# A change to a kernel

A Trainium2 kernel in raw Bass. Each change is traced through the code before it is run; then its result is given, and at the end why.

## The inputs

From the reference program:

~~~python
kernel_name = 'mk_flamingo_gated_d2_seqx_r4_b6da94'
~~~

The reference program's inputs, by name, type and shape:

~~~text
x: float32 [4, 512, 512]
ctx_2048: float32 [4, 512, 512]
mask_BxSxS2_ff0: float32 [4, 512, 512]
g_xattn: float32 [2]
g_ffn: float32 [2]
L0_ffn_w_r: float32 [512]
L0_ffn_b_r: float32 []
L0_ffn_w1: float32 [512, 2048]
L0_ffn_b1: float32 [2048]
L0_ffn_w2: float32 [2048, 512]
L0_ffn_b2: float32 [512]
L1_xattn_wq: float32 [512, 512]
L1_xattn_bq: float32 [512]
L1_xattn_wk: float32 [512, 512]
L1_xattn_bk: float32 [512]
L1_xattn_wv: float32 [512, 512]
L1_xattn_bv: float32 [512]
L1_xattn_wo: float32 [512, 512]
L1_xattn_bo: float32 [512]
L1_ffn_W1: float32 [2048, 512]
L1_ffn_W2: float32 [512, 2048]
~~~

## The kernel

This version passes the check below. Parts that the changes do not touch are left out, as marked.

~~~python
from contextlib import ExitStack
import concourse.bass as bass
from concourse import mybir
F32 = mybir.dt.float32
BF16 = mybir.dt.bfloat16
I32 = mybir.dt.int32
I16 = mybir.dt.int16
F32R = mybir.dt.float32r
FP8 = mybir.dt.float8e4
ALU = mybir.AluOpType
ACT = mybir.ActivationFunctionType
AX = mybir.AxisListType
P = 128
# ... lines 14 to 65 left out
):
    with ExitStack() as ctx:
        sh = Shared()
        C = x.shape[2]
# ... lines 70 to 78 left out
        sh.psum = [ctx.enter_context(nc.psum_tensor(f"psum{i}", [P, 512], F32)) for i in range(8)]
# ... lines 80 to 91 left out
def layer0(nc, sh, x, ctx_in, g_xattn, g_ffn, w_r, b_r, w1, b1, w2, b2, wq, wk, wv, wo, bw1, bw2):
    B, S, C = x.shape
    DF = w1.shape[1]
    T = S // P
# ... lines 96 to 102 left out
    ident, ident_b, ones, gates, psum, psum_b = sh.ident, sh.ident_b, sh.ones, sh.gates, sh.psum, sh.psum_b
    gate_x0, gate_f0 = gates[:, 0:1], gates[:, 2:3]
    with ExitStack() as ctx:
# ... lines 106 to 130 left out
        earlier = sb("earlier", [P, T, S], BF16)
# ... lines 132 to 257 left out
        with nc.Block() as block:
# ... lines 259 to 363 left out
            def _(act):
# ... lines 365 to 376 left out
                def sigmoid(b, n):
# ... lines 378 to 380 left out
                    act.copy(sig_hi[:, n, :], sig[:, n, :]).then_inc(sig_hi_ready, 1)
                def spread_scores(b, bank):
                    act.wait_ge(score_psum, b + 1)
                    act.copy(score_row[min(b, 1)][:, :], bank[:, :]).then_inc(score_row_ready, 1)
                def cross_attend(b, more):
                    sigmoid(b, 0)
                    for c in range(CT_):
                        act.wait_ge(ctxT_psum, b * CT_ + c + 1)
                        act.copy(ctxT_hi[:, c, :], psum[4 + c][:, :]).then_inc(ctxT_hi_ready, 1)
# ... lines 390 to 393 left out
                    if more:
                        centred_highs(b + 1)
                        context_highs(b + 1)
                    for k in range(b, CT_ if b == B - 2 else min(b + 1, B - 2)):
                        act.wait_ge(w1_loaded, k * 16 + 16)
                        act.copy(w1_hi[:, k, :], w1_raw[:, k, :]).then_inc(w1_hi_ready, 1)
# ... lines 400 to 408 left out
                def selected_highs(b):
                    for i in range(2):
                        act.wait_ge(xsel_psum, 2 * b + i + 1)
                        act.copy(xselT_hi[b % 2][:, 2 * i:2 * i + 2, :], sel_bank(2 * b + i)[:, :]).then_inc(xsel_hi_ready, 1)
# ... lines 413 to 441 left out
                def weights(slot):
# ... lines 443 to 455 left out
                    if 1 <= m <= 8:
                        if second:
                            turned_chunk(m - 1, 1)
                        elif m == 8:
# ... lines 460 to 486 left out
            def _(pe):
# ... lines 488 to 492 left out
                def cross_attend(b, more):
# ... lines 494 to 603 left out
            def _(dve):
# ... lines 605 to 668 left out
                def cross_attend(b, more):
                    if more:
# ... lines 671 to 682 left out
                    if more:
# ... lines 684 to 688 left out
                    if more:
# ... lines 690 to 697 left out
                    if more:
# ... lines 699 to 730 left out
                def feed_forward(b, more):
                    if more:
# ... lines 733 to 774 left out
def layer1(nc, sh, ctx_in, mask, bq, bk, bv, bo, out):
    B, S, C = ctx_in.shape
    DF = sh.bw1T.shape[2]
    T = S // P
# ... lines 779 to 781 left out
    HEADS = 16
    HD = C // HEADS
    HPG = P // HD
    GROUPS = HEADS // HPG
    UNITS = GROUPS * HPG * T
    Q_SCALE = float(HD) ** -0.5
    ident, ident_b, ones, psum, psum_b, psum_i = sh.ident, sh.ident_b, sh.ones, sh.psum, sh.psum_b, sh.psum_i
    gate_x1, gate_f1 = sh.gates[:, 1:2], sh.gates[:, 3:4]
    with ExitStack() as ctx:
# ... lines 791 to 803 left out
        attnT = sb("attnT", [P, 2, 256])
# ... lines 805 to 836 left out
        held = sb("held", [P, 16])
# ... lines 838 to 848 left out
        neg_max = sb("neg_max", [P, UNITS])
# ... lines 850 to 855 left out
        probsT = at("probsT", [P, 2, HPG, T, 2 * P], F32, arena)
# ... lines 857 to 879 left out
        wv_in, wq_in, wo_in, wk_in = [at(f"w_in2{i}", [P, CT_, C], F32, q4_at + 8 * K * i) for i in range(4)]
        w_whole = at("w_whole2", [P, 2, CT_, C], BF16, q4_at + 40 * K)
        bias_cols_loaded = sem("bias_cols_loaded")
        bias_rows_loaded = sem("bias_rows_loaded")
        bq_ready = sem("bq_ready")
        chain1 = sem("chain1")
        linear_psum = sem("linear_psum")
        linear_act_ready = sem("linear_act_ready")
        linear_dve_ready = sem("linear_dve_ready")
        x_loaded = sem("x_loaded2")
        c_loaded = sem("c_loaded2")
        m_loaded = sem("m_loaded")
        chain2 = sem("chain2")
        ctxT_psum = sem("ctxT_psum2")
        ctxT_ready = sem("ctxT_ready2")
        k_psum = sem("k_psum")
        k_hi_ready = sem("k_hi_ready")
        k_lo_ready = sem("k_lo_ready")
        k_stacked = sem("k_stacked")
        first_k_stacked = sem("first_k_stacked")
        first_q_stacked = [sem("first_q_stacked_0"), sem("first_q_stacked_1")]
        v_psum = sem("v_psum")
        v_ready = sem("v_ready")
        qx_ready = sem("qx_ready")
        sx_ready = sem("sx_ready")
        sxrow_psum = sem("sxrow_psum")
        sxrow_ready = sem("sxrow_ready")
        qxT_psum = sem("qxT_psum")
        qxT_ready = sem("qxT_ready")
        q_psum = sem("q_psum")
        q_scaled = sem("q_scaled")
        q_hi_ready = sem("q_hi_ready")
        q_lo_ready = sem("q_lo_ready")
        q_stacked = [sem("q_stacked_0"), sem("q_stacked_1")]
        x_used = sem("x_used")
        rstd_q_ready = sem("rstd_q_ready")
        xnq_ready = sem("xnq_ready")
        inv_q_ready = sem("inv_q_ready")
        xnq_rounding = sem("xnq_rounding")
        out_scaled = sem("out_scaled")
        x3_ready = sem("x3_ready")
        score_psum = sem("score_psum2")
        masked_ready = sem("masked_ready")
        probs_ready = sem("probs_ready")
        pT_psum = sem("pT_psum")
        pT_ready = [sem("pT_ready_even"), sem("pT_ready_odd")]
        av_psum = sem("av_psum")
        av_ready = sem("av_ready")
        o_psum = sem("o_psum")
        o_ready = sem("o_ready")
        out_psum = sem("out_psum")
        h_psum = sem("h_psum2")
        h_ready = sem("h_ready2")
        hq_ready = sem("hq_ready")
        hqT_psum = sem("hqT_psum")
        hqT_act_ready = sem("hqT_act_ready")
        hqT_dve_ready = sem("hqT_dve_ready")
        h_inv_ready = sem("h_inv_ready")
        h_rounding = sem("h_rounding")
# ... lines 939 to 954 stand in the diff
            hg, i = divmod(s - LAG - UH - delay - UH + 1, UH)
            return hg if 0 <= hg < HG and i == 0 else None
        def unit(u):
            hg, i = divmod(u, UH)
            return hg, i // 2, 2 * (hg % 2) + i % 2
        LN_LINKS = 2 * T + 3 + 3 * NEWTON_STEPS
        FIRST_LINKS = LN_LINKS + T + 3
        Q_LINKS = LN_LINKS + 2
        CHAIN2 = Q_LINKS + HG + 3 + 1 + LN_LINKS + T + 4 + 4 * T + FQ - 1
        def layer_norm(dve, link, src):
            layer_norm_stats(dve, link, src, stats)
            layer_norm_root(dve, link, stats, mv, var, rstd, nr_a, nr_b)
        with nc.Block() as block:
            @block.gpsimd
            def _(pool):
                def batch(b):
                    for t in range(T):
                        pool.wait_ge(out_scaled, b * T + t + 1)
                        pool.tensor_tensor(xres[:, t, :], xres[:, t, :], xn[:, t, :], ALU.add).then_inc(x3_ready, 1)
                for c, stacked in enumerate(first_q_stacked):
                    pool.wait_ge(q_hi_ready, c + 1)
                    pool.wait_ge(q_lo_ready, c + 1)
                    for g, part in enumerate((q_hi0, q_hi0, q_lo0, q_lo0)):
                        for r in range(HPG):
                            pool.dma_start(q4[HD * g:HD * (g + 1), c * HPG + r, :].bitcast(F32),
                                           part[c][HD * r:HD * (r + 1), :].bitcast(F32)).then_inc(stacked, 16)
                for b in range(B):
                    batch(b)
            @block.sync
            def _(sp):
                def load_context(b, c_in):
                    sp.dma_start(c_in[:, :, :], rows(ctx_in, b)).then_inc(c_loaded, 16)
                def stack_keys(b):
                    sp.wait_ge(k_hi_ready, b * CT_ + CT_)
                    sp.wait_ge(k_lo_ready, b * CT_ + CT_)
                    for g, part in enumerate((k_hi, k_lo, k_hi, k_lo)):
                        for r in range(HPG):
                            sp.dma_start(k4[HD * g:HD * (g + 1), r::HPG, :].bitcast(F32),
                                         part[HD * r:HD * (r + 1), :, :].bitcast(F32)).then_inc(k_stacked, 16)
                def stack_queries(b, q_hi, q_lo):
                    for half in range(2):
                        sp.wait_ge(q_hi_ready, b * CT_ + 2 * half + 2)
                        sp.wait_ge(q_lo_ready, b * CT_ + 2 * half + 2)
                        for g, part in enumerate((q_hi, q_hi, q_lo, q_lo)):
                            for r in range(HPG):
                                heads = slice(2 * half * HPG + r, 2 * (half + 1) * HPG, HPG)
                                sp.dma_start(q4[HD * g:HD * (g + 1), heads, :].bitcast(F32),
                                             part[HD * r:HD * (r + 1), 2 * half:2 * half + 2, :].bitcast(F32)
                                             ).then_inc(q_stacked[half], 16)
                load_context(0, c_in0)
                sp.wait_ge(sh.x2_stored[0], 32)
                sp.dma_start(x_in[:, :, :], tiles(sh.x_mid[0])).then_inc(x_loaded, 16)
                sp.dma_start(bq_col[:, :], bq.rearrange("(c p) -> p c", p=P),
                             allow_slow_non_contiguous=True).then_inc(bias_cols_loaded, 16)
                sp.dma_start(bk_col[:, :], bk.rearrange("(c p) -> p c", p=P),
                             allow_slow_non_contiguous=True).then_inc(bias_cols_loaded, 16)
                sp.dma_start(bv_row[:, :], bv.partition_broadcast(P)).then_inc(bias_rows_loaded, 16)
                sp.dma_start(bo_row[:, :], bo.partition_broadcast(P)).then_inc(bias_rows_loaded, 16)
                for stored in sh.x2_stored:
# ... lines 1014 to 1017 left out
                for g, part in enumerate((k_hi0, k_lo0, k_hi0, k_lo0)):
                    for r in range(HPG):
                        sp.dma_start(k4[HD * g:HD * (g + 1), r, :].bitcast(F32),
                                     part[0][HD * r:HD * (r + 1), :].bitcast(F32)).then_inc(first_k_stacked, 16)
                sp.wait_ge(k_hi_ready, CT_)
                sp.wait_ge(k_lo_ready, CT_)
                for g, part in enumerate((k_hi_rest, k_lo_rest, k_hi_rest, k_lo_rest)):
                    for r in range(HPG):
                        sp.dma_start(k4[HD * g:HD * (g + 1), HPG + r::HPG, :].bitcast(F32),
                                     part[HD * r:HD * (r + 1), :, :].bitcast(F32)).then_inc(k_stacked, 16)
# ... lines 1028 to 1030 left out
                for g, part in enumerate((q_hi_last, q_hi_last, q_lo_rest, q_lo_rest)):
                    for r in range(HPG):
                        sp.dma_start(q4[HD * g:HD * (g + 1), 2 * HPG + r::HPG, :].bitcast(F32),
                                     part[HD * r:HD * (r + 1), :, :].bitcast(F32)).then_inc(q_stacked[1], 16)
                for b in range(B - 1):
                    sp.wait_ge(x_used, b * T + T)
                    load_context(b + 1, c_in)
                    sp.wait_ge(ctxT_psum, (b + 2) * CT_)
                    sp.dma_start(x_in[:, :, :], tiles(sh.x_mid[b + 1])).then_inc(x_loaded, 16)
                    stack_keys(b + 1)
                    stack_queries(b + 1, q_hi, q_lo)
                    for half in range(2):
                        sp.wait_ge(q_stacked[half], (b + 1 + half) * 16 * STACKS)
                    sp.dma_start(m_in[:, :, :], rows(mask, b + 1)).then_inc(m_loaded, 16)
                    sp.wait_ge(x_done, b * T + T + 1)
                    sp.dma_start(rows(out, b), xres[:, :, :]).then_inc(out_stored, 16)
                sp.wait_ge(x_done, B * T + 1)
                sp.dma_start(rows(out, B - 1), xres[:, :, :]).then_inc(out_stored, 16)
                sp.wait_ge(out_stored, 16 * B + 1)
            @block.scalar
            def _(act):
                for c in range(CT_):
                    act.wait_ge(linear_psum, c + 1)
                    act.copy(wqT[:, c, :], psum_b[c][:, 0:C]).then_inc(linear_act_ready, 1)
                for c in range(CT_):
                    act.wait_ge(linear_psum, 2 * CT_ + c + 1)
                    act.copy(wkT[:, c, :], psum[c][:, :]).then_inc(linear_act_ready, 1)
                act.wait_ge(linear_psum, 4 * CT_ + 1)
                act.copy(swo_row[:, :], psum[0][:, :]).then_inc(linear_act_ready, 1)
                def turned_context(b):
                    for c in range(CT_):
                        act.wait_ge(ctxT_psum, b * CT_ + c + 1)
                        act.copy(ctxT[:, c, :], psum[CONTEXT_BANKS[c]][:, :]).then_inc(ctxT_ready, 1)
                def key_highs(b, tiles, k_hi=by_tile(k_hi)):
                    for c in tiles:
                        act.wait_ge(k_psum, b * CT_ + c + 1)
                        act.activation(k_hi[c], psum[4 + c][:, :], ACT.Identity,
                                       bias=bk_col[:, c:c + 1]).then_inc(k_hi_ready, 1)
                def turned_rows(n, qxT=qxT):
                    for i in range(2):
                        act.wait_ge(qxT_psum, 2 * n + i + 1)
                        act.activation(qxT[:, 2 * i:2 * i + 2, :], psum_i[i][:, :], ACT.Identity,
                                       bias=low_col[:, 0:1]).then_inc(qxT_ready, 1)
                def query_scales(b):
                    act.wait_ge(sxrow_psum, b + 1)
                    act.copy(sx_row[:, :], psum[3][:, :]).then_inc(sxrow_ready, 1)
                def normed_queries(b):
                    act.wait_ge(rstd_q_ready, b + 1)
                    for t in range(T):
                        act.activation(xnq[:, t, :], x_in[:, t, :], ACT.Identity, scale=rstd_q[:, t:t + 1],
                                       bias=shift_q[:, t:t + 1]).then_inc(xnq_ready, 1)
                def rounded_queries(b):
                    act.wait_ge(inv_q_ready, b + 1)
                    for t in range(T):
                        act.activation(xnq[:, t, :], xnq[:, t, :], ACT.Identity, scale=inv_q[:, t:t + 1],
                                       bias=turn_col[:, 0:1]).then_inc(xnq_rounding, 1)
                def query_highs(b, q_hi):
                    for c in range(CT_):
                        act.wait_ge(q_scaled, b * CT_ + c + 1)
                        act.activation(q_hi[c], xn[:, c, :], ACT.Identity,
                                       bias=bq_col[:, c:c + 1]).then_inc(q_hi_ready, 1)
                def attend(b, more):
                    for s in range(STEPS):
                        if more and s == UNITS + LAG + 1:
                            turned_context(b + 1)
                        u = s - LAG
                        if 0 <= u < UNITS and u % 2 == 1:
                            hg, r, nt = unit(u)
                            if hg == 1:
                                act.wait_ge(k_stacked, b * 16 * STACKS + 16 * STACKS)
                                act.wait_ge(q_stacked[1], b * 16 * STACKS + 16 * STACKS)
                            if hg >= 2:
                                act.wait_ge(av_psum, b * HG + hg - 1)
                            act.wait_ge(pT_psum, b * UNITS + u + 1)
                            act.copy(probsT[:, (hg + 1) % 2, r, :, (nt % 2) * P:(nt % 2) * P + P],
                                     turn_bank(u)[:, :].rearrange("p (l n) -> p l n", l=T)).then_inc(pT_ready[1], 1)
                        if s < UNITS:
                            u = s
                            hg, r, nt = unit(u)
                            h = (hg // 2) * HPG + r
                            act.wait_ge(masked_ready, b * UNITS + u + 1)
                            if u >= 4:
                                act.wait_ge(pT_psum, b * UNITS + u - 3)
# ... lines 1114 to 1123 stand in the diff
                        if t == 3 and f == 0:
                            act.wait_ge(hqT_psum, b * T * 2 + 2)
                        act.activation(hact[:, t % 3, 512 * f:512 * f + 512], psum[2 + f][:, :], ACT.Silu,
                                       scale=h_unit[:, t:t + 1]).then_inc(h_ready, 1)
                def round_hidden(b, t):
                    act.wait_ge(h_inv_ready, b + 1)
                    act.activation(hact[:, t % 3, :], hact[:, t % 3, :], ACT.Identity, scale=h_inv[:, t:t + 1],
                                   bias=turn_col[:, 0:1]).then_inc(h_rounding, 1)
                def hidden_turned(b, t, banks):
                    for i in banks:
                        act.wait_ge(hqT_psum, (b * T + t) * 2 + i + 1)
                        act.activation(hqT[:, t % 2, 8 * i:8 * i + 8, :], psum_i[i][:, :], ACT.Identity,
                                       bias=low_col[:, 0:1]).then_inc(hqT_act_ready, 1)
                def batch(b, more):
                    attend(b, more)
                    if more:
                        key_highs(b + 1, range(2))
                    turned_rows(3 * b + 1)
                    if more:
                        normed_queries(b)
                        key_highs(b + 1, range(2, CT_))
                        rounded_queries(b)
                        query_scales(b + 1)
                        turned_rows(3 * b + 2, qxqT)
                        turned_rows(3 * b + 3)
                        query_highs(b + 1, by_tile(q_hi))
                        act.wait_ge(k_stacked, (b + 2) * 16 * STACKS)
                    else:
                        turned_rows(3 * b + 2)
                    hidden(b, 0)
                    hidden(b, 1)
                    hidden(b, 2)
                    hidden_turned(b, 0, range(2))
                    hidden(b, 3)
                    hidden_turned(b, 1, range(2))
                    round_hidden(b, 2)
                    hidden_turned(b, 2, range(1))
                    hidden_turned(b, 3, range(1))
                turned_context(0)
                act.wait_ge(bias_cols_loaded, 32)
                act.mul(bq_col[:, :], bq_col[:, :], Q_SCALE).then_inc(bq_ready, 1)
                key_highs(0, range(CT_), k_hi0)
                query_scales(0)
                turned_rows(0)
                act.wait_ge(bq_ready, 1)
                query_highs(0, q_hi0)
                for b in range(B - 1):
                    batch(b, True)
                batch(B - 1, False)
            @block.tensor
            def _(pe):
                for i in range(2):
                    for c in range(CT_):
                        for t in range(CT_):
                            mm = pe.transpose(psum_b[4 * i + c][:, t * P:(t + 1) * P], w_whole[:, i, t, c * P:(c + 1) * P],
                                              ident_b[:, :])
                        mm.then_inc(linear_psum, 1)
                for i, (w, ready) in enumerate(((wk_in, linear_act_ready), (wv_in, linear_dve_ready))):
                    for c in range(CT_):
# ... lines 1183 to 1197 left out
                def context(b, c_in):
                    pe.wait_ge(c_loaded, b * 16 + 16)
                    for c in range(CT_):
                        for t in range(T):
                            mm = pe.transpose(psum[CONTEXT_BANKS[c]][:, t * P:(t + 1) * P], c_in[:, t, c * P:(c + 1) * P],
                                              ident[:, :])
                        mm.then_inc(ctxT_psum, 1)
                def keys(b, tiles):
                    pe.wait_ge(ctxT_ready, b * CT_ + CT_)
                    for o in tiles:
                        for c in range(CT_):
                            mm = pe.matmul(psum[4 + o][:, :], wkT[:, c, o * P:(o + 1) * P], ctxT[:, c, :],
                                           start=(c == 0), stop=(c == CT_ - 1))
                        mm.then_inc(k_psum, 1)
                def values(b, tiles):
                    for t in tiles:
                        pe.wait_ge(k_hi_ready, b * CT_ + t + 1)
                        pe.wait_ge(k_lo_ready, b * CT_ + t + 1)
                        for c in range(CT_):
                            mm = pe.matmul(psum[4 + t][:, :], ctxT[:, c, t * P:(t + 1) * P], wvT[:, c, :],
                                           start=(c == 0), stop=(c == CT_ - 1))
                        mm.then_inc(v_psum, 1)
                def query_rows(b, scale, rounded, ready, count):
                    pe.wait_ge(sx_ready, b + 1)
                    for t in range(T):
                        mm = pe.transpose(psum[3][:, t * P:(t + 1) * P], scale[:, t:t + 1].to_broadcast([P, P]), ident[:, :])
                    mm.then_inc(sxrow_psum, 1)
                    pe.wait_ge(ready, count)
                    turn_rows(rounded)
                def queries(qxT, banks):
                    for o in range(CT_):
                        for c in range(CT_):
                            mm = pe.matmul(banks[o][:, :], wqT[:, c, o * P:(o + 1) * P], qxT[:, c, :],
                                           start=(c == 0), stop=(c == CT_ - 1))
                        mm.then_inc(q_psum, 1)
                def score(b, u):
                    hg, r, nt = unit(u)
                    h = (hg // 2) * HPG + r
                    pe.matmul(psum[u % SCORE_BANKS][:, :], q4[:, h, nt * P:(nt + 1) * P], k4[:, h, :],
                              start=True, stop=True).then_inc(score_psum, 1)
                def first_scores(b):
                    if b == 0:
                        pe.wait_ge(first_k_stacked, 16 * STACKS)
                        pe.wait_ge(first_q_stacked[0], 16 * STACKS)
                    else:
                        pe.wait_ge(k_stacked, b * 16 * STACKS + 16 * STACKS)
                        pe.wait_ge(q_stacked[0], b * 16 * STACKS)
                    for u in range(SCORE_BANKS):
                        score(b, u)
                def attend(b, more):
                    for s in range(STEPS):
                        if SCORE_BANKS <= s < UNITS:
                            u = s
                            if b == 0 and u == UNITS // 4:
                                pe.wait_ge(k_stacked, 16 * STACKS)
                                pe.wait_ge(first_q_stacked[1], 16 * STACKS)
                            if u == UNITS // 2:
                                pe.wait_ge(q_stacked[1], b * 16 * STACKS + 16 * STACKS)
                            pe.wait_ge(probs_ready, b * UNITS + u - SCORE_BANKS + 1)
                            score(b, u)
                        u = s - LAG
                        if 0 <= u < UNITS:
                            pe.wait_ge(probs_ready, b * UNITS + u + 1)
# ... lines 1261 to 1266 stand in the diff
                        hg, i = divmod(s - LAG - UH, UH)
                        if 0 <= hg < HG and i % AV_STEPS == 0:
                            if i == 0:
                                for k in range(2):
# ... lines 1271 to 1293 stand in the diff
                    pe.matmul(bank[:, 0:1], ident_b[:, :], ident_b[:, 0:1], start=True, stop=True)
                def up(b, t, more=False):
                    for f in range(FQ):
                        if more and f == 2:
                            pe.wait_ge(q_scaled, (b + 2) * CT_)
                        if t >= 1:
                            pe.wait_ge(h_ready, (b * T + t - 1) * FQ + f + 1)
                        hold(psum[2 + f])
                        for c in range(CT_):
                            mm = pe.matmul(psum[2 + f][:, :], qxT[:, c, t * P:(t + 1) * P],
                                           bw1T[:, c, 512 * f:512 * f + 512], start=(c == 0), stop=(c == CT_ - 1))
                        mm.then_inc(h_psum, 1)
                def turn_hidden(b, t):
                    if t == 2:
                        pe.wait_ge(h_rounding, b + 1)
                    else:
                        pe.wait_ge(hq_ready, b * (T - 1) + min(t, 2) + 1)
                    for i in range(2):
                        if t == 3 and i == 1:
                            pe.wait_ge(hqT_dve_ready, 2 * b + 1)
                        elif t >= 1:
                            pe.wait_ge(hqT_act_ready, 6 * b + 2 * t - 1 + i)
                        for j in range(8):
                            mm = pe.transpose(psum_b[i][:, j * P:(j + 1) * P],
                                              low_halves(hact[:, t % 3, (8 * i + j) * P:(8 * i + j + 1) * P]),
                                              ident_b[:, :])
                        mm.then_inc(hqT_psum, 1)
                def down_ready(b, t):
                    pe.wait_ge(hqT_act_ready, 6 * b + min(2 * t + 2, t + 3))
                    if t >= 2:
                        pe.wait_ge(hqT_dve_ready, 2 * b + t - 1)
                        pe.wait_ge(x_done, b * T + t - 1 + 1)
                def down(b, t):
                    hold(psum[6 + t % 2])
                    for f in range(FT):
                        mm = pe.matmul(psum[6 + t % 2][:, :], hqT[:, t % 2, f, :], bw2T[:, f, :],
                                       start=(f == 0), stop=(f == FT - 1))
                    mm.then_inc(down_psum, 1)
                def batch(b, more):
                    attend(b, more)
                    if more:
                        keys(b + 1, range(2))
                    pe.wait_ge(qx_ready, b * 2 * T + 2 * T)
                    turn_rows(xn)
                    pe.wait_ge(qxT_ready, b * 6 + 4)
                    for t in range(T):
                        for c in range(CT_):
                            mm = pe.matmul(psum[(2, 3, 0, 1)[t]][:, :], qxT[:, c, t * P:(t + 1) * P], woT[:, c, :],
                                           start=(c == 0), stop=(c == CT_ - 1))
                        mm.then_inc(out_psum, 1)
                    n = 0
                    if more:
                        n = 2
                        keys(b + 1, range(2, CT_))
                        values(b + 1, range(T - 1))
                        pe.wait_ge(out_scaled, b * T + T)
                        query_rows(b + 1, scale_q, xnq, xnq_rounding, (b + 1) * T)
                        values(b + 1, range(T - 1, T))
                        pe.wait_ge(qxT_ready, b * 6 + 6)
                    pe.wait_ge(qx_ready, b * 2 * T + 3 * T)
                    turn_rows(xn)
                    if more:
# ... lines 1356 to 1358 left out
                    if more:
                        pe.wait_ge(sxrow_ready, b + 2)
                    up(b, 0, more)
# ... lines 1362 to 1375 left out
                    if more:
# ... lines 1377 to 1397 left out
            def _(dve):
# ... lines 1399 to 1403 left out
                dve.tensor_scalar(swq_col[:, :], sh.w_scale[:, 0, :], Q_SCALE, None, ALU.mult).then_inc(chain1, 1)
                for c in range(CT_):
                    dve.wait_ge(linear_psum, 3 * CT_ + c + 1)
                    dve.tensor_copy(wvT[:, c, :], psum[4 + c][:, :]).then_inc(linear_dve_ready, 1)
                dve.memset(held[:, 7:8], 0.0).then_inc(x_done, 1)
                dve.memset(held[:, 8:9], 0.0).then_inc(out_stored, 1)
                dve.wait_ge(chain1, 3)
                def quantize():
                    for t in range(T):
                        dve.tensor_scalar(xn[:, t, :], xn[:, t, :], inv[:, t:t + 1], TURN, ALU.mult,
                                          ALU.add).then_inc(qx_ready, 1)
                def normed(link, src):
                    layer_norm(dve, link, src)
                    for t in range(T):
                        dve.tensor_scalar(xn[:, t, :], src[:, t, :], mv[:, t, 0:1], rstd[:, t:t + 1],
                                          ALU.subtract, ALU.mult).then_inc(link.sem, 1)
                        link.count += 1
                    link.wait()
                def w8_scales(link):
                    link(dve.tensor_reduce(amax[:, :], xn[:, :, :], AX.X, ALU.max, apply_absolute_value=True))
                    link(dve.tensor_scalar(scale[:, :], amax[:, :], 1.0 / QMAX, W8_EPS, ALU.mult, ALU.max))
                    link(dve.reciprocal(inv[:, :], scale[:, :]))
                def key_lows(b, tiles, k_hi=by_tile(k_hi), k_lo=by_tile(k_lo)):
                    for c in tiles:
                        dve.wait_ge(k_hi_ready, b * CT_ + c + 1)
                        dve.scalar_tensor_tensor(k_lo[c], psum[4 + c][:, :], bk_col[:, c:c + 1],
                                                 k_hi[c].bitcast(F32), ALU.add, ALU.subtract).then_inc(k_lo_ready, 1)
                def biased_values(b, tiles):
                    for t in tiles:
                        dve.wait_ge(v_psum, b * T + t + 1)
                        dve.tensor_tensor(vv[:, t, :], psum[4 + t][:, :], bv_row[:, :], ALU.add).then_inc(v_ready, 1)
                def query_rows(b, link):
                    dve.wait_ge(x_loaded, b * 16 + 16)
                    normed(link, x_in)
                    w8_scales(link)
                    dve.memset(held[:, 9:10], 0.0).then_inc(sx_ready, 1)
                    quantize()
                def query_stats(b, link):
                    layer_norm_stats(dve, link, x_in, stats)
                    layer_norm_root(dve, link, stats, mv, var, rstd_q, nr_a, nr_b)
                    dve.scalar_tensor_tensor(shift_q[:, :], mv[:, :, 0], -1.0, rstd_q[:, :],
                                             ALU.mult, ALU.mult).then_inc(rstd_q_ready, 1)
                def query_scales(b, link):
                    dve.wait_ge(xnq_ready, b * T + T)
                    link(dve.tensor_reduce(amax[:, :], xnq[:, :, :], AX.X, ALU.max, apply_absolute_value=True))
                    link(dve.tensor_scalar(scale_q[:, :], amax[:, :], 1.0 / QMAX, W8_EPS, ALU.mult, ALU.max))
                    dve.reciprocal(inv_q[:, :], scale_q[:, :]).then_inc(inv_q_ready, 1)
                    dve.memset(held[:, 9:10], 0.0).then_inc(sx_ready, 1)
                def scaled_queries(b, banks):
                    dve.wait_ge(sxrow_ready, b + 1)
                    for c in range(CT_):
                        dve.wait_ge(q_psum, b * CT_ + c + 1)
                        dve.scalar_tensor_tensor(xn[:, c, :], banks[c][:, :], swq_col[:, c:c + 1], sx_row[:, :],
                                                 ALU.mult, ALU.mult).then_inc(q_scaled, 1)
                def query_lows(b, q_hi, q_lo):
                    for c in range(CT_):
                        dve.wait_ge(q_hi_ready, b * CT_ + c + 1)
                        dve.scalar_tensor_tensor(q_lo[c], xn[:, c, :], bq_col[:, c:c + 1],
                                                 q_hi[c].bitcast(F32), ALU.add, ALU.subtract).then_inc(q_lo_ready, 1)
# ... lines 1463 to 1471 stand in the diff
                def mask_first_scores(b):
                    dve.wait_ge(m_loaded, b * 16 + 16)
                    for u in range(SCORE_BANKS):
                        mask_score(b, u)
                def attend(b, link):
                    for s in range(STEPS):
                        if SCORE_BANKS <= s < UNITS:
                            mask_score(b, s)
                        if RESIDUAL_STEP <= s < RESIDUAL_STEP + T:
                            t = s - RESIDUAL_STEP
                            if b == 0:
                                dve.wait_ge(first_q_stacked[1], 16 * STACKS)
                                dve.wait_ge(q_stacked[1], 16 * STACKS)
                            dve.wait_ge(out_stored, b * 16 + 1)
                            dve.scalar_tensor_tensor(xres[:, t, :], bo_row[:, :], gate_x1, x_in[:, t, :],
                                                     ALU.mult, ALU.add).then_inc(x_used, 1)
                        u = s - LAG
                        if 0 <= u < UNITS and u % 2 == 0:
                            hg, r, nt = unit(u)
                            if hg == 1:
                                dve.wait_ge(k_stacked, b * 16 * STACKS + 16 * STACKS)
                                dve.wait_ge(q_stacked[1], b * 16 * STACKS + 16 * STACKS)
                            if hg >= 2:
                                dve.wait_ge(av_psum, b * HG + hg - 1)
# ... lines 1496 to 1516 stand in the diff
                    if t == 0:
                        for f in range(FQ):
                            dve.wait_ge(h_ready, b * T * FQ + f + 1)
                            dve.tensor_reduce(h_part[:, f:f + 1], hact[:, 0, 512 * f:512 * f + 512], AX.X, ALU.max,
                                              apply_absolute_value=True).then_inc(link.sem, 1)
                            link.count += 1
                        link.wait()
                        link(dve.tensor_reduce(h_amax[:, 0:1], h_part[:, :], AX.X, ALU.max))
                    else:
                        dve.wait_ge(h_ready, (b * T + t + 1) * FQ)
                        link(dve.tensor_reduce(h_amax[:, t:t + 1], hact[:, t % 3, :], AX.X, ALU.max,
                                               apply_absolute_value=True))
                    link(dve.tensor_scalar(h_scale[:, t:t + 1], h_amax[:, t:t + 1], BIT_EPS, 1.0 / QMAX,
                                           ALU.max, ALU.mult))
                    ins = dve.reciprocal(h_inv[:, t:t + 1], h_scale[:, t:t + 1])
                    if t == 2:
                        ins.then_inc(h_inv_ready, 1)
                    else:
                        link(ins)
                def round_hidden(t):
                    dve.tensor_scalar(hact[:, t % 3, :], hact[:, t % 3, :], h_inv[:, t:t + 1], TURN,
                                      ALU.mult, ALU.add).then_inc(hq_ready, 1)
                def row_scale(t, link):
                    link(dve.tensor_scalar(gscale[:, t:t + 1], h_scale[:, t:t + 1], bw_mean[:, 1:2], gate_f1,
                                           ALU.mult, ALU.mult))
                def hidden_turned(b, t):
                    dve.wait_ge(hqT_psum, (b * T + t) * 2 + 2)
                    dve.tensor_scalar(hqT[:, t % 2, 8:16, :], psum_i[1][:, :], -LOW, None, ALU.add).then_inc(hqT_dve_ready, 1)
                def residual(b, t):
                    dve.wait_ge(down_psum, b * T + t + 1)
                    dve.scalar_tensor_tensor(xres[:, t, :], psum[6 + t % 2][:, :], gscale[:, t:t + 1], xres[:, t, :],
                                             ALU.mult, ALU.add).then_inc(x_done, 1)
                def batch(b, more):
                    link = Link(dve, chain2, CHAIN2, b)
                    link.count = FIRST_LINKS
                    attend(b, link)
                    dve.wait_ge(o_ready, b * HG + HG)
                    w8_scales(link)
                    quantize()
                    link(dve.tensor_scalar(gscale[:, :], scale[:, :], gate_x1, None, ALU.mult))
                    if more:
                        key_lows(b + 1, range(1))
                        dve.wait_ge(x_loaded, b * 16 + 32)
                        query_stats(b, link)
                        key_lows(b + 1, range(1, 2))
                    def residual_stats(t):
                        dve.wait_ge(x3_ready, b * T + t + 1)
                        dve.bn_stats(stats[:, t, :], xres[:, t, :]).then_inc(link.sem, 1)
                        link.count += 1
                    for t in range(T):
                        dve.wait_ge(out_psum, b * T + t + 1)
                        dve.scalar_tensor_tensor(xn[:, t, :], psum[(2, 3, 0, 1)[t]][:, :], gscale[:, t:t + 1], swo_row[:, :],
                                                 ALU.mult, ALU.mult).then_inc(out_scaled, 1)
                        if not more and t >= 2:
                            residual_stats(t - 2)
                    if more:
                        query_scales(b, link)
                        key_lows(b + 1, range(2, 3))
                    for t in range(0 if more else T - 2, T):
                        residual_stats(t)
                    if more:
# ... lines 1578 to 1583 left out
                    if more:
# ... lines 1585 to 1591 left out
                    if more:
# ... lines 1593 to 1610 left out
                    if more:
                        mask_first_scores(b + 1)
                    residual(b, 3)
                    assert link.count == FIRST_LINKS + CHAIN2 - (0 if more else Q_LINKS), link.count
# ... lines 1615 to 1649 left out
~~~

## The check

Each version is built for the chip and then run in the instruction-level simulator with its race detector on. The run must end, and the outputs must be finite and agree with the reference within bounds. A version can fail by a data race, a semaphore race, a deadlock, NaN or inf, wrong values, a read of memory that it has not written, or a refusal by the build. The simulator fills memory that was never written with NaN and refuses most reads of bytes that still belong to an earlier tile.

## Change 1, to the kernel above

~~~diff
--- before.py
+++ after.py
@@ -939,16 +939,17 @@
         down_psum = sem("down_psum")
         x_done = sem("x_done")
         out_stored = sem("out_stored")
-        LAG = 3
+        LAG = 4
         RESIDUAL_STEP = 24
-        SCORE_BANKS, TURN_BANKS = 3, 3
+        SCORE_BANKS, TURN_BANKS = 4, 3
         HALF = 2 * P
         HG = 2 * GROUPS
         UH = UNITS // HG
         STACKS = HPG * 4
         AV_STEPS = 4
-        STEPS = UNITS + LAG + UH + 3
-        CONTEXT_BANKS = (0, 1, 2, 4)
+        STEPS = UNITS + LAG + UH + 1
+        OUT_BANK = 7
+        CONTEXT_BANKS = (0, 1, 2, 3)
         def turn_bank(u):
             return psum[SCORE_BANKS + u % TURN_BANKS]
         def past_half_group(s, delay):
@@ -1114,10 +1115,10 @@
                             act.activation(probs[:, u % 4, :], psum[u % SCORE_BANKS][:, :], ACT.Exp, scale=-1.0,
                                            bias=neg_max[:, u:u + 1],
                                            accum_out=prob_sum[:, nt, h:h + 1]).then_inc(probs_ready, 1)
-                        hg = past_half_group(s, 1)
+                        hg = past_half_group(s, AV_STEPS - UH)
                         if hg is not None:
                             act.wait_ge(av_psum, b * HG + hg + 1)
-                            act.copy(attnT[:, hg % 2, :], psum[6 + hg % 2][:, 0:HALF]).then_inc(av_ready, 1)
+                            act.copy(attnT[:, hg % 2, :], psum[OUT_BANK][:, 0:HALF]).then_inc(av_ready, 1)
                 def hidden(b, t):
                     for f in range(FQ):
                         act.wait_ge(h_psum, (b * T + t) * FQ + f + 1)
@@ -1261,6 +1262,8 @@
                             if u >= TURN_BANKS:
                                 v = u - TURN_BANKS
                                 pe.wait_ge(pT_ready[v % 2], b * (UNITS // 2) + v // 2 + 1)
+                            elif b and SCORE_BANKS + u == OUT_BANK - 1:
+                                pe.wait_ge(x_done, b * T)
                             for l in range(T):
                                 mm = pe.transpose(turn_bank(u)[:, l * P:(l + 1) * P], probs[:, u % 4, l * P:(l + 1) * P], ident[:, :])
                             mm.then_inc(pT_psum, 1)
@@ -1271,23 +1274,23 @@
                                     pe.wait_ge(pT_ready[k], b * (UNITS // 2) + (hg + 1) * UH // 2)
                                 if more and hg == HG - 1:
                                     context(b + 1, c_in)
-                                if hg >= 2:
-                                    pe.wait_ge(o_ready, b * HG + hg - 1)
-                                else:
+                                if hg == 0:
                                     pe.wait_ge(x_done, b * T + 1)
                             for l in range(T * i // UH, T * (i + AV_STEPS) // UH):
                                 for r in range(HPG):
                                     h = (hg // 2) * HPG + r
-                                    mm = pe.matmul(psum[6 + hg % 2][HD * r:HD * (r + 1), 0:HALF],
+                                    mm = pe.matmul(psum[OUT_BANK][HD * r:HD * (r + 1), 0:HALF],
                                                    vv[:, l, h * HD:(h + 1) * HD],
                                                    probsT[:, (hg + 1) % 2, r, l, :], start=(l == 0), stop=(l == T - 1))
                             if l == T - 1:
                                 mm.then_inc(av_psum, 1)
-                        hg = past_half_group(s, 3)
+                        hg = past_half_group(s, 0)
                         if hg is not None:
                             pe.wait_ge(av_ready, b * HG + hg + 1)
+                            if hg:
+                                pe.wait_ge(o_ready, b * HG + hg)
                             for k in range(2):
-                                mm = pe.transpose(psum[6 + hg % 2][:, HALF + k * P:HALF + (k + 1) * P],
+                                mm = pe.transpose(psum[OUT_BANK][:, HALF + k * P:HALF + (k + 1) * P],
                                                   attnT[:, hg % 2, k * P:(k + 1) * P], ident[:, :])
                             mm.then_inc(o_psum, 1)
                 def hold(bank):
@@ -1463,9 +1466,6 @@
                 def mask_score(b, u):
                     hg, r, nt = unit(u)
                     dve.wait_ge(score_psum, b * UNITS + u + 1)
-                    if u >= 4:
-                        dve.wait_ge(probs_ready, b * UNITS + u - 3)
-                    dve.memset(held[:, u % 4:u % 4 + 1], 0.0)
                     bank = psum[u % SCORE_BANKS]
                     dve.tensor_tensor_reduce(bank[:, :], bank[:, :], m_in[:, nt, :], -1.0, LOWEST,
                                              ALU.add, ALU.min, neg_max[:, u:u + 1]).then_inc(masked_ready, 1)
@@ -1496,21 +1496,21 @@
                             dve.wait_ge(pT_psum, b * UNITS + u + 1)
                             dve.tensor_copy(probsT[:, (hg + 1) % 2, r, :, (nt % 2) * P:(nt % 2) * P + P],
                                             turn_bank(u)[:, :].rearrange("p (l n) -> p l n", l=T)).then_inc(pT_ready[0], 1)
-                        hg = past_half_group(s, 2)
+                        hg = past_half_group(s, 0)
                         if hg is not None:
                             g, n0 = hg // 2, 2 * (hg % 2)
                             dve.wait_ge(probs_ready, b * UNITS + (hg + 1) * UH)
                             dve.reciprocal(prob_inv[:, n0:n0 + 2, g * HPG:(g + 1) * HPG],
                                            prob_sum[:, n0:n0 + 2, g * HPG:(g + 1) * HPG]).then_inc(link.sem, 1)
                             link.count += 1
-                        hg = past_half_group(s, 3)
+                        hg = past_half_group(s, 1)
                         if hg is not None:
                             g, n0 = hg // 2, 2 * (hg % 2)
                             link.wait()
                             dve.wait_ge(o_psum, b * HG + hg + 1)
                             dve.tensor_tensor(
                                 xn[:, n0:n0 + 2, g * P:(g + 1) * P].rearrange("p t (r d) -> p t r d", r=HPG),
-                                psum[6 + hg % 2][:, HALF:2 * HALF].rearrange("p (t r d) -> p t r d", t=2, r=HPG),
+                                psum[OUT_BANK][:, HALF:2 * HALF].rearrange("p (t r d) -> p t r d", t=2, r=HPG),
                                 prob_inv[:, n0:n0 + 2, g * HPG:(g + 1) * HPG].unsqueeze(3).broadcast_to([P, 2, HPG, HD]),
                                 ALU.mult).then_inc(o_ready, 1)
                 def hidden_scales(b, t, link):
~~~

### Trace

1. The hunks in order.
- Constants: `LAG` 3→4, `SCORE_BANKS` 3→4, `STEPS` loses 2 and gains 1, new `OUT_BANK = 7`, `CONTEXT_BANKS` ends in 3. Scores use banks 0-3, `turn_bank` banks 4-6.
- ACT: the `attnT` copy reads bank 7, delay `AV_STEPS - UH`.
- PE: new `x_done` wait before a turn transpose.
- PE: AV matmuls and output transposes go to bank 7; the `o_ready` wait moves to the transposes (delay 0); `x_done` wait only for hg 0.
- DVE `mask_score`: `probs_ready` wait and `held` memset removed.
- DVE: reciprocal delay 0, normalising multiply delay 1, reading bank 7.

2. Sizes. A score fills 512 columns, so S=512, T=4. Weight transposes give `CT_`=4, C=512. HD=32, HPG=4, GROUPS=4, UNITS=64, HG=8, UH=8. `STEPS`=64+4+8+1=77 (s=0..76). `past_half_group(s, d)` gives hg at s = 19+d+8hg. ACT copy: 15+8hg. PE transposes and DVE reciprocal: 19+8hg. DVE multiply: 20+8hg. AV halves (l=0,1 and l=2,3): s=12+8hg and 16+8hg. For hg=7: 71, 75, 76, all inside the loop, so the link counts stay at 8 per batch.

3. Does the ACT copy at step 15+8hg deadlock on `av_psum`, raised at PE step 16+8hg? For hg=0, PE up to step 16 needs `probs_ready`≥13 (score 16, turn 12) and `pT_ready` of unit 9. ACT issues exp 15 earlier in step 15 and copied unit 9 at step 13. DVE mask 15 needs score 15 from PE step 15. None of these lies behind the ACT wait. PE step 19 needs exp 15, done, and `av_ready` 1. Unit 15's turn waits for unit 12's copy on DVE step 16, which follows mask 16, needing only score 16. No cycle. For hg=7, ACT step 71 waits for PE step 72, which needs `pT_ready`≥32, from ACT step 67.

4. Score banks. Score u waits `probs_ready`≥u−3, exp of u−4 on the same bank u%4. DVE's mask writes after `score_psum`≥u+1, which follows that wait, so the removed `probs_ready` wait (same value u−3) is carried through PE. `neg_max` has a column per unit. The removed memset wrote `held[:, 0:4]`; no printed line reads `held`. The neighbours of the mask are now a wait and the residual or copy instruction, sharing no written bytes.

5. `probs[:, u % 4]`: exp u waits `pT_psum`≥u−3, the turn of u−4, issued at PE step u after score u. That turn needs exp u−4 and the copy of u−7. Both come earlier; progress holds with `LAG`=4.

6. Turn banks at batch start. Bank 6 now takes unit 2. It last held `down(b-1, 2)`, read by `residual(b-1, 2)`. With the memset's one increment, `x_done` after that residual is 1+(b−1)·4+3 = 4b, matching `pe.wait_ge(x_done, b * T)` at 4+u==6. Banks 4 and 5 were turn banks already. For b=0, bank 6 held values tile 2; DVE's prologue, lines 1615-1649, and PE's, 1377-1397, are left out. `first_scores` now also writes bank 3, last read by `hidden(b,3)` f=1 on ACT. The position of that call is left out, as it is for bank 2.

7. Context into banks 0-3 at PE step 68. Bank 3's last score is unit 63; PE waited `probs_ready`≥64 at step 67. `turned_context` runs at ACT step 69, before the step 71 wait. `keys` writes banks 4 and 5 after `pT_ready`≥32 was met. Later writes to banks 0-3 follow `ctxT_ready`≥(b+1)·4+4 in `keys`.

8. Bank 7 across half-groups. Accesses for hg=0: PE writes [0:256] at steps 12, 16; ACT reads them; PE waits `av_ready`≥1 at step 19 and writes [256:512]; DVE reads [256:512] at its step 20 after `o_psum`≥1. Then AV for hg=1 starts at PE step 20 in [0:256] of the same bank. Against the ACT read it is ordered by the `av_ready` wait of step 19. Is it ordered against the DVE read?

9. The old wait `o_ready, b * HG + hg - 1` is gone from the AV matmuls. The new one, `o_ready`≥hg, stands at step 19+8hg: for hg=1 at step 27, after both AV halves (20, 24). The waits PE passes in step 20 before the AV: `probs_ready`≥17, `pT_ready` of unit 13, `pT_ready[k]`≥8 (units 14, 15). Unit 14's copy is DVE step 18, before the multiply. Exp 16 depends on mask 16, DVE step 16. Nothing from DVE step 20's multiply reaches PE here. Lines 1267-1270 are printed; no hidden wait sits there.

10. So `o_psum` fires and releases DVE to read bank 7, columns 256-511, all 128 partitions, while PE writes columns 0-255 on the four quadrants (HD=32 each). The Trainium skill, PSUM — Partial Sum Buffer, states that two engines on one bank and quadrant collide even at disjoint columns, and that guarding must go by bank. The second half too: step 24 waits at most for exp 20, which needs mask 20, issued before the multiply in DVE step 20; the copy of unit 16 and 17 likewise gives no later edge. Unit 17's copy is on ACT; unit 16's precedes the multiply. The pair is unordered for hg=0 in batch 0 and every later pair up to hg=6/7. In the passing code consecutive half-groups sat in banks 6 and 7.

11. A second pair: the ACT read for hg=1 follows `av_psum`≥2 (PE step 24), which by step 10 is not ordered after the DVE read for hg=0. Two readers of bank 7 on different engines, also a collision by that page.

12. Accumulation bits. Order on PE: transposes hg (19), AV hg+1 start (20), second half (24), transposes (27). No transpose falls inside an open group; the four r groups use separate quadrants. Values are sound where no collision strikes.

13. Remaining places. The reciprocal waits `probs_ready`≥(hg+1)·8. `link.wait()` precedes the multiply. `attnT[:, hg % 2]` rewritten at hg+2 follows `av_psum`, later on PE than transposes hg. For hg=0, `x_done`≥4b+1 covers `residual(b-1, 3)` in bank 7. After the loop, bank 7 is written by `values` t=3 or `down`, behind `qx_ready`, which follows `o_ready`≥8 on DVE.

14. Weighing. No deadlock, shape or count fault appeared. The first fault is the unordered pair in bank 7: PE's AV matmul at step 20 against DVE's read for hg=0, missing its edge on every schedule. The bytes are disjoint, so the outcome depends on the race detector tracking PSUM by bank; the check names bank conflicts among its races. Should it compare bytes only, the version would pass. The forecast is a data race.

Verdict before the run: it fails with a data race (chance of passing: 27 in 100).

### Result

The version failed with a data race.

~~~text
PsumBankConflict: PSUM bank conflict (core 0): PE WRITE(psum7) and the earlier DVE READ(psum7) both use PSUM bank 7, partitions 0-31, and nothing orders them: the earlier instruction is DVE instruction #516 and engine PE is only synchronized with DVE instructions through #509.
Prior Instruction I-9687 : DVE TensorTensor wait:S[o_psum]>=1 out=[dt.float32@xn2_set:[[2048, 128], [512, 2], [1, 128]]] in=[dt.float32@psum7_set+256:[[512, 128], [1, 256]], dt.float32@prob_inv_set:[[64, 128], [16, 2], [1, 4], [0, 32]]] op=AluOpType.mult  update:S[o_ready]++1
Current Instruction I-5445 :  PE Matmult wait:S[pT_ready_odd]>=8 out=[dt.float32@psum7_set:[[512, 32], [1, 256]]] in=[dt.float32@probsT_3147_set:[[8192, 128], [1, 256]], dt.float32@vv_set:[[2048, 128], [1, 32]]] start_tensor_calc=True stop_tensor_calc=False tile_size=(128, 32) tile_position=(0, 0) 
~~~

## Trying a fix

Steps 9 and 10 found this pair: the current matmul, waiting for `pT_ready_odd` at 8, starts half-group 1, while DVE instruction 516 reads half-group 0. PE knows DVE only through 509. The `o_ready` wait must precede the AV write; this also closes step 11's pair.

~~~diff
--- before.py
+++ after.py
@@ -1275,5 +1275,7 @@
                                 if more and hg == HG - 1:
                                     context(b + 1, c_in)
-                                if hg == 0:
+                                if hg:
+                                    pe.wait_ge(o_ready, b * HG + hg)
+                                else:
                                     pe.wait_ge(x_done, b * T + 1)
                             for l in range(T * i // UH, T * (i + AV_STEPS) // UH):
@@ -1288,6 +1290,4 @@
                         if hg is not None:
                             pe.wait_ge(av_ready, b * HG + hg + 1)
-                            if hg:
-                                pe.wait_ge(o_ready, b * HG + hg)
                             for k in range(2):
                                 mm = pe.transpose(psum[OUT_BANK][:, HALF + k * P:HALF + (k + 1) * P],
~~~

PE now starts half-group hg after DVE has read hg-1; the later transposes inherit that order. The risk is a deadlock: at step 20 the multiply needs mask 20, unit 16's turn and `o_psum` 1, all issued on PE before the wait. At step 68 no score or turn remains. The chief doubt is the left-out position of `first_scores`, which now also writes bank 3; down's waits likely cover it. Chance of passing: 87 in 100.

The patched version passed the check.

The run confirms that this `o_ready` wait closes the conflict and brings no deadlock; it does not test the removed later wait alone, and the patched version was not run on a chip. The patch cures the fault, giving up the overlap of the next AV matmuls with the multiply. "this also closes step 11's pair" is false for hg=1, which was already ordered; hg=7 against hg=6 was open. In "mask 20 ... all issued on PE", PE issues the score; the mask is DVE's. "likely cover it" guessed at left-out lines.

## Why change 1 failed

The rule comes from the message and from the Trainium skill, PSUM — Partial Sum Buffer: two engines on one bank and quadrant must be ordered, even at disjoint columns. In the original kernel, neighbouring half-groups alternated between banks 6 and 7, and `o_ready, b * HG + hg - 1` covered the reuse two groups later. By that page, a chip raises `PSUM_COLLISION` and the reader mostly gets wrong data when the two accesses collide; near the edge of the overlap the data can be wrong with no error raised (not run).

The trace in hindsight. Steps 8 to 10 decided it. The message also settles step 14's doubt: between two engines the detector tracks PSUM by bank and partitions, not by bytes. Step 14's support, "the check names bank conflicts among its races", is false: the printed check names only a data race and a semaphore race.

Step 11 is false for hg=1, "not ordered after the DVE read for hg=0": ACT's copy at step 23 follows exp 23, which waits `masked_ready`>=24, raised by a DVE instruction after the step 20 multiply. The pair is open only for hg=7 against hg=6 (no message showed it). The patched version lacks it, since `av_psum` there follows the `o_ready` wait.

Step 13, "written by `values` t=3 or `down`", omits `keys` with o=3, the first writer when `more` holds, also behind `qx_ready`.

Step 4's list of the mask's neighbours, "the residual or copy instruction", omits another mask, the reciprocal and the multiply; these share no written bytes with it either.

Step 6 rested on left-out lines.

To carry over. When two alternating PSUM banks are folded into one, list every engine's accesses to that bank and find an order, through one wait or a chain of waits, between each pair on different engines that shares a quadrant, even at disjoint columns. A wait moved later on TensorE no longer guards the matmuls before it, so those that share a bank and quadrant with the access it waited for must be ordered after that access another way.
